# Earlier FFN prefetch through a rearranged SBUF overlay, with the start-up order of the gathers, rope and mixing rearranged

A Trainium2 kernel in raw Bass, reviewed for correctness before it was run.

## The reference

~~~python
import numpy as np
import jax
import jax.numpy as jnp
def _softmax(x, axis=-1):
    return jax.nn.softmax(x, axis=axis)
def _gelu(x):
    return jax.nn.gelu(x, approximate=True)
def _silu(x):
    return jax.nn.silu(x)
def _sigmoid(x):
    return jax.nn.sigmoid(x)
def _layernorm(x, axis=-1, eps=1e-05):
    m = jnp.mean(x, axis=axis, keepdims=True)
    v = jnp.var(x, axis=axis, keepdims=True)
    return (x - m) / jnp.sqrt(v + eps)
def _scatter_add(tgt, idx, src, axis=0):
    return tgt.at[idx].add(src)
def _segment_sum(src, seg, n):
    return jax.ops.segment_sum(src, seg, n)
kernel_name = 'mk_adaln_attn_ffn_d1_seqx_r4_b85a25'
def setup_inputs(seed: int=0):
    np.random.seed(seed)
    _w = jnp.asarray
    def _rec_inputs():
        import jax
        import jax.numpy as jnp
        _rk = jax.random.key(seed)
        x = -7.109e-05 + 0.9999 * jax.random.normal(jax.random.fold_in(_rk, 1), (64, 64, 512), jnp.float32)
        _lenS = 64 - jax.random.randint(jax.random.fold_in(_rk, 7), (64,), 0, max(1, 64 // 4) + 1, jnp.int32)
        _lenS2 = 64 - jax.random.randint(jax.random.fold_in(_rk, 8), (64,), 0, max(1, 64 // 4) + 1, jnp.int32)
        itok_B_1_198 = jax.random.randint(jax.random.fold_in(_rk, 11), (64,), 1, 199, jnp.int32)
        itok_B_0_6 = jax.random.randint(jax.random.fold_in(_rk, 12), (64,), 0, 7, jnp.int32)
        return (x, itok_B_1_198, itok_B_0_6)
    x, itok_B_1_198, itok_B_0_6 = _rec_inputs()
    def _L0_cond_setup():
        import jax, jax.numpy as jnp
        import numpy as np
        B, C, T = (128, 64, 512)
        S, D = (200, 64)
        key = jax.random.key(seed)
        k1, k2, k3 = jax.random.split(key, 3)
        x = jax.random.normal(k1, (B, C, T), dtype=jnp.float32)
        conditions = jax.random.randint(k2, (B,), 0, S, dtype=jnp.int64)
        weights = jax.random.normal(k3, (S, C, D), dtype=jnp.float32) / jnp.sqrt(jnp.float32(C))
        return {'x': x, 'conditions': conditions, 'weights': weights}
    _L0_cond_all = _L0_cond_setup()
    _L0_cond_in = {k: v for k, v in _L0_cond_all.items() if k in ('weights',)}
    del _L0_cond_all
    def _L0_attn_setup():
        import jax, jax.numpy as jnp
        import numpy as np
        import math
        HIDDEN = 512
        NUM_HEADS = 16
        NUM_KV_HEADS = 8
        HEAD_DIM = HIDDEN // NUM_HEADS
        ROPE_THETA = 1000000.0
        SPARSITY_RATIO = 0.5
        VISION_SPARSITY_RATIO = 0.4
        BATCH = 2
        SEQ = 512
        def rotate_half(x):
            h = x.shape[-1] // 2
            return jnp.concatenate([-x[..., h:], x[..., :h]], axis=-1)
        key = jax.random.key(seed)
        ks = jax.random.split(key, 12)
        s = 1.0 / math.sqrt(HIDDEN)
        return {'hidden_states': jax.random.normal(ks[0], (BATCH, SEQ, HIDDEN), jnp.float32), 'Wq': jax.random.normal(ks[1], (HIDDEN, NUM_HEADS * HEAD_DIM), jnp.float32) * s, 'bq': jax.random.normal(ks[2], (NUM_HEADS * HEAD_DIM,), jnp.float32) * 0.01, 'Wk': jax.random.normal(ks[3], (HIDDEN, NUM_KV_HEADS * HEAD_DIM), jnp.float32) * s, 'bk': jax.random.normal(ks[4], (NUM_KV_HEADS * HEAD_DIM,), jnp.float32) * 0.01, 'Wv': jax.random.normal(ks[5], (HIDDEN, NUM_KV_HEADS * HEAD_DIM), jnp.float32) * s, 'bv': jax.random.normal(ks[6], (NUM_KV_HEADS * HEAD_DIM,), jnp.float32) * 0.01, 'Wo': jax.random.normal(ks[7], (NUM_HEADS * HEAD_DIM, HIDDEN), jnp.float32) * s, 'bo': jax.random.normal(ks[8], (HIDDEN,), jnp.float32) * 0.01, 'Wr': jax.random.normal(ks[9], (HIDDEN, NUM_HEADS), jnp.float32) * s, 'br': jax.random.normal(ks[10], (NUM_HEADS,), jnp.float32) * 0.01}
    _L0_attn_all = _L0_attn_setup()
    _L0_attn_in = {k: v for k, v in _L0_attn_all.items() if k in ('Wq', 'bq', 'Wk', 'bk', 'Wv', 'bv', 'Wo', 'bo', 'Wr', 'br')}
    del _L0_attn_all
    def _L0_cond2_setup():
        import jax, jax.numpy as jnp
        import numpy as np
        B, T, D_IN, D_OUT = (16, 512, 512, 512)
        N_ADAPTERS, RANK = (8, 16)
        key = jax.random.key(seed)
        k_x, k_w, k_a, k_b, k_s, k_idx = jax.random.split(key, 6)
        x = jax.random.normal(k_x, (B, T, D_IN), dtype=jnp.float32)
        W = jax.random.normal(k_w, (D_OUT, D_IN), dtype=jnp.float32) * (1.0 / np.sqrt(D_IN))
        A = jax.random.normal(k_a, (N_ADAPTERS, RANK, D_IN), dtype=jnp.float32) * 0.02
        Bm = jax.random.normal(k_b, (N_ADAPTERS, D_OUT, RANK), dtype=jnp.float32) * 0.02
        scalings = jnp.ones((N_ADAPTERS,), dtype=jnp.float32)
        adapter_idx = jax.random.randint(k_idx, (B,), 0, N_ADAPTERS, dtype=jnp.int32)
        return {'x': x, 'W': W, 'A': A, 'Bm': Bm, 'scalings': scalings, 'adapter_idx': adapter_idx}
    _L0_cond2_all = _L0_cond2_setup()
    _L0_cond2_in = {k: v for k, v in _L0_cond2_all.items() if k in ('W', 'A', 'Bm', 'scalings')}
    del _L0_cond2_all
    def _L0_ffn_setup():
        import jax, jax.numpy as jnp
        import numpy as np
        BLOCK_SIZE = 32
        HIDDEN_SIZE = 512
        MLP_DIM = 4096
        NVFP4_LUT = jnp.array([0.0, 0.5, 1.0, 1.5, 2.0, 3.0, 4.0, 6.0, 0.0, -0.5, -1.0, -1.5, -2.0, -3.0, -4.0, -6.0], dtype=jnp.float32)
        def dequant_nvfp4(W_packed, scales, block=BLOCK_SIZE):
            N = W_packed.shape[0]
            low = W_packed & 15
            high = W_packed >> 4 & 15
            idx = jnp.stack([low, high], axis=-1).reshape(N, -1)
            vals = NVFP4_LUT[idx]
            K = vals.shape[1]
            vals = vals.reshape(N, K // block, block) * scales[:, :, None]
            return vals.reshape(N, K)
        key = jax.random.key(seed)
        ks = jax.random.split(key, 7)
        x = jax.random.normal(ks[0], (4, 32, HIDDEN_SIZE), dtype=jnp.float32)
        gate_W_packed = jax.random.randint(ks[1], (MLP_DIM, HIDDEN_SIZE // 2), 0, 64, dtype=jnp.int32)
        gate_scales = jax.random.uniform(ks[2], (MLP_DIM, HIDDEN_SIZE // BLOCK_SIZE), dtype=jnp.float32) * 0.1 + 0.001
        up_W_packed = jax.random.randint(ks[3], (MLP_DIM, HIDDEN_SIZE // 2), 0, 64, dtype=jnp.int32)
        up_scales = jax.random.uniform(ks[4], (MLP_DIM, HIDDEN_SIZE // BLOCK_SIZE), dtype=jnp.float32) * 0.1 + 0.001
        down_W_packed = jax.random.randint(ks[5], (HIDDEN_SIZE, MLP_DIM // 2), 0, 64, dtype=jnp.int32)
        down_scales = jax.random.uniform(ks[6], (HIDDEN_SIZE, MLP_DIM // BLOCK_SIZE), dtype=jnp.float32) * 0.1 + 0.001
        return {'x': x, 'gate_W_packed': gate_W_packed, 'gate_scales': gate_scales, 'up_W_packed': up_W_packed, 'up_scales': up_scales, 'down_W_packed': down_W_packed, 'down_scales': down_scales}
    _L0_ffn_all = _L0_ffn_setup()
    _L0_ffn_in = {k: v for k, v in _L0_ffn_all.items() if k in ('gate_W_packed', 'gate_scales', 'up_W_packed', 'up_scales', 'down_W_packed', 'down_scales')}
    del _L0_ffn_all
    return {'x': x, 'itok_B_1_198': itok_B_1_198, 'itok_B_0_6': itok_B_0_6, 'L0_cond_weights': _L0_cond_in['weights'], 'L0_attn_Wq': _L0_attn_in['Wq'], 'L0_attn_bq': _L0_attn_in['bq'], 'L0_attn_Wk': _L0_attn_in['Wk'], 'L0_attn_bk': _L0_attn_in['bk'], 'L0_attn_Wv': _L0_attn_in['Wv'], 'L0_attn_bv': _L0_attn_in['bv'], 'L0_attn_Wo': _L0_attn_in['Wo'], 'L0_attn_bo': _L0_attn_in['bo'], 'L0_attn_Wr': _L0_attn_in['Wr'], 'L0_attn_br': _L0_attn_in['br'], 'L0_cond2_W': _L0_cond2_in['W'], 'L0_cond2_A': _L0_cond2_in['A'], 'L0_cond2_Bm': _L0_cond2_in['Bm'], 'L0_cond2_scalings': _L0_cond2_in['scalings'], 'L0_ffn_gate_W_packed': _L0_ffn_in['gate_W_packed'], 'L0_ffn_gate_scales': _L0_ffn_in['gate_scales'], 'L0_ffn_up_W_packed': _L0_ffn_in['up_W_packed'], 'L0_ffn_up_scales': _L0_ffn_in['up_scales'], 'L0_ffn_down_W_packed': _L0_ffn_in['down_W_packed'], 'L0_ffn_down_scales': _L0_ffn_in['down_scales']}
def reference(x, itok_B_1_198, itok_B_0_6, L0_cond_weights, L0_attn_Wq, L0_attn_bq, L0_attn_Wk, L0_attn_bk, L0_attn_Wv, L0_attn_bv, L0_attn_Wo, L0_attn_bo, L0_attn_Wr, L0_attn_br, L0_cond2_W, L0_cond2_A, L0_cond2_Bm, L0_cond2_scalings, L0_ffn_gate_W_packed, L0_ffn_gate_scales, L0_ffn_up_W_packed, L0_ffn_up_scales, L0_ffn_down_W_packed, L0_ffn_down_scales):
    import jax
    import jax.numpy as jnp
    def _L0_cond_ref(x, conditions, weights):
        import jax, jax.numpy as jnp
        import numpy as np
        B, C, T = (128, 64, 512)
        S, D = (200, 64)
        w = weights[conditions]
        return jnp.einsum('bct,bcd->bdt', x, w)
    def _L0_attn_ref(hidden_states, Wq, bq, Wk, bk, Wv, bv, Wo, bo, Wr, br):
        import jax, jax.numpy as jnp
        import numpy as np
        import math
        HIDDEN = 512
        NUM_HEADS = 16
        NUM_KV_HEADS = 8
        HEAD_DIM = HIDDEN // NUM_HEADS
        ROPE_THETA = 1000000.0
        SPARSITY_RATIO = 0.5
        VISION_SPARSITY_RATIO = 0.4
        BATCH = 2
        SEQ = 512
        def rotate_half(x):
            h = x.shape[-1] // 2
            return jnp.concatenate([-x[..., h:], x[..., :h]], axis=-1)
        bsz, q_len, _ = hidden_states.shape
        q = (hidden_states @ Wq + bq).reshape(bsz, q_len, NUM_HEADS, HEAD_DIM).transpose(0, 2, 1, 3)
        k = (hidden_states @ Wk + bk).reshape(bsz, q_len, NUM_KV_HEADS, HEAD_DIM).transpose(0, 2, 1, 3)
        v = (hidden_states @ Wv + bv).reshape(bsz, q_len, NUM_KV_HEADS, HEAD_DIM).transpose(0, 2, 1, 3)
        pos = jnp.arange(q_len, dtype=jnp.float32)
        inv_freq = 1.0 / ROPE_THETA ** (jnp.arange(0, HEAD_DIM, 2, dtype=jnp.float32) / HEAD_DIM)
        freqs = pos[:, None] * inv_freq[None, :]
        emb = jnp.concatenate([freqs, freqs], axis=-1)
        cos = jnp.cos(emb)[None, None, :, :]
        sin = jnp.sin(emb)[None, None, :, :]
        q = q * cos + rotate_half(q) * sin
        k = k * cos + rotate_half(k) * sin
        n_rep = NUM_HEADS // NUM_KV_HEADS
        k = jnp.repeat(k, n_rep, axis=1)
        v = jnp.repeat(v, n_rep, axis=1)
        routing = jax.nn.sigmoid(hidden_states @ Wr + br).transpose(0, 2, 1)
        ratio = VISION_SPARSITY_RATIO if q_len > 128 else SPARSITY_RATIO
        topk = max(1, min(int(q_len * ratio), q_len))
        _, idx = jax.lax.top_k(routing, topk)
        mask = jax.vmap(jax.vmap(lambda i: jnp.zeros((q_len,), bool).at[i].set(True)))(idx)
        scores = jnp.einsum('bhqd,bhkd->bhqk', q, k) / math.sqrt(HEAD_DIM)
        sparse = jnp.where(mask[:, :, None, :], scores, -jnp.inf)
        probs = jax.nn.softmax(sparse.astype(jnp.float32), axis=-1).astype(q.dtype)
        out = jnp.einsum('bhqk,bhkd->bhqd', probs, v)
        out = out.transpose(0, 2, 1, 3).reshape(bsz, q_len, NUM_HEADS * HEAD_DIM)
        return out @ Wo + bo
    def _L0_cond2_ref(x, W, A, Bm, scalings, adapter_idx):
        import jax, jax.numpy as jnp
        import numpy as np
        B, T, D_IN, D_OUT = (16, 512, 512, 512)
        N_ADAPTERS, RANK = (8, 16)
        H = jnp.einsum('btd,od->bto', x, W)
        A_b = A[adapter_idx]
        B_b = Bm[adapter_idx]
        s_b = scalings[adapter_idx]
        xa = jnp.einsum('btd,brd->btr', x, A_b)
        delta = jnp.einsum('btr,bor->bto', xa, B_b)
        delta = jax.lax.stop_gradient(delta * s_b[:, None, None])
        return H + delta
    def _L0_ffn_ref(x, gate_W_packed, gate_scales, up_W_packed, up_scales, down_W_packed, down_scales):
        import jax, jax.numpy as jnp
        import numpy as np
        BLOCK_SIZE = 32
        HIDDEN_SIZE = 512
        MLP_DIM = 4096
        NVFP4_LUT = jnp.array([0.0, 0.5, 1.0, 1.5, 2.0, 3.0, 4.0, 6.0, 0.0, -0.5, -1.0, -1.5, -2.0, -3.0, -4.0, -6.0], dtype=jnp.float32)
        def dequant_nvfp4(W_packed, scales, block=BLOCK_SIZE):
            N = W_packed.shape[0]
            low = W_packed & 15
            high = W_packed >> 4 & 15
            idx = jnp.stack([low, high], axis=-1).reshape(N, -1)
            vals = NVFP4_LUT[idx]
            K = vals.shape[1]
            vals = vals.reshape(N, K // block, block) * scales[:, :, None]
            return vals.reshape(N, K)
        B, S, H = x.shape
        xt = x.reshape(B * S, H)
        Wg = dequant_nvfp4(gate_W_packed, gate_scales)
        Wu = dequant_nvfp4(up_W_packed, up_scales)
        Wd = dequant_nvfp4(down_W_packed, down_scales)
        gate = jnp.einsum('th,nh->tn', xt, Wg)
        up = jnp.einsum('th,nh->tn', xt, Wu)
        gelu = jnp.tanh(0.7978845608028654 * (gate + 0.044715 * gate ** 3)) * gate * 0.5 + gate * 0.5
        inter = gelu * up
        out = jnp.einsum('tn,hn->th', inter, Wd)
        return out.reshape(B, S, H)
    x = x + _L0_attn_ref(_L0_cond_ref(x, itok_B_1_198, L0_cond_weights), L0_attn_Wq, L0_attn_bq, L0_attn_Wk, L0_attn_bk, L0_attn_Wv, L0_attn_bv, L0_attn_Wo, L0_attn_bo, L0_attn_Wr, L0_attn_br)
    x = x + _L0_ffn_ref(_L0_cond2_ref(x, L0_cond2_W, L0_cond2_A, L0_cond2_Bm, L0_cond2_scalings, itok_B_0_6), L0_ffn_gate_W_packed, L0_ffn_gate_scales, L0_ffn_up_W_packed, L0_ffn_up_scales, L0_ffn_down_W_packed, L0_ffn_down_scales)
    return x
_drawn_inputs = setup_inputs
def setup_inputs(seed=0):
    import zlib
    import numpy as np
    out = dict(_drawn_inputs(seed))
    spreads = {'L0_cond2_scalings': (1.0, 0.6)}
    factors = {'L0_attn_bq': 8.0, 'L0_attn_bk': 39.088, 'L0_attn_bv': 5.378, 'L0_attn_bo': 7.645}
    for name, (base, spread) in spreads.items():
        noise = np.random.default_rng([zlib.crc32(name.encode()), seed]).standard_normal(out[name].shape)
        drawn = base * np.exp(spread * noise) if base else spread * noise
        out[name] = jnp.asarray(drawn.astype(out[name].dtype))
    for name, factor in factors.items():
        out[name] = (out[name] * factor).astype(out[name].dtype)
    return out
~~~

## The kernel before

This version passed the check below.

Parts that the change does not touch are left out, as marked.

~~~python
from contextlib import ExitStack
import numpy as np
import concourse.bass as bass
from concourse import mybir
F32 = mybir.dt.float32
F32R = mybir.dt.float32r
I32 = mybir.dt.int32
U32 = mybir.dt.uint32
BF16 = mybir.dt.bfloat16
ALU = mybir.AluOpType
ACT = mybir.ActivationFunctionType
AX_X = mybir.AxisListType.X
P = 128
HEADS, KV_HEADS, HD = 16, 8, 32
ROPE_THETA = 1000000.0
RANK, ADAPTERS = 16, 8
TOK = 256
TILE = 512
SIGMOID_ONE = 24 * float(np.log(2.0))
SIGMOID_ZERO = -88.72
PICKED = -1.0e30
MASKED = -1.0e30
GELU_CUBIC = 0.044715
GELU_SCALE = 0.7978845608028654
HI, LO = 0, 1
def split_product(passes):
    return [(HI, HI), (HI, LO), (LO, HI)]
THREE = split_product(3)
def build(nc, a, out):
    B, C, D = a["x"].shape
    NCP = a["gate_packed"].shape[0]
    KC = D // P
    NB = TOK // C
    NP = NB // 2
    NT = B // NB
    NF = B * C // TILE
    NQ = TILE // P
    GB = 4
    NG = NCP // GB
    NS = 2 * GB
    TOPK = C // 2
    assert D == TILE and C == 64 and NCP >= 2 * GB and NT % 2 == 0 and NF >= 4 and NCP == 2 * NF and NT == 2 * NF
    ATT_SCALE = HD ** -0.5
    h_scr = nc.dram_tensor("h_scratch", (NF, P, KC, 2, TILE), F32, kind="Internal").ap()
    w_scr = nc.dram_tensor("w_scratch", (NCP, P, 3, 2, 2, 512), F32, kind="Internal").ap()
    z_scr = nc.dram_tensor("z_scratch", (NT, NB, HEADS, C), F32, kind="Internal").ap()
    m_scr = nc.dram_tensor("m_scratch", (NT, NB, HEADS, C), BF16, kind="Internal").ap()
# ... lines 48 to 51 left out
    with ExitStack() as ctx:
        def sem(name):
            return ctx.enter_context(nc.semaphore(name))
        def sb_in(stack):
            return lambda name, shape, dt: stack.enter_context(nc.sbuf_tensor(name, shape, dt))
        def ps_in(stack):
            return lambda name, shape, dt: stack.enter_context(nc.psum_tensor(name, shape, dt))
# ... lines 59 to 61 left out
        magnitude = sb("magnitude", [P, 512], I32)
        signed_scale = sb("signed_scale", [P, 2, 512], I32)
        lut_line = sb("lut_line", [P, 512], F32)
        lut_v = sb("lut_v", [P, 2, 512], F32)
        w_parts = sb("w_parts", [P, 2, 2, 512], F32R)
        with ExitStack() as token_stage:
            sb = sb_in(token_stage)
            ps = ps_in(token_stage)
            wq = sb("wq", [P, 2, KC, 512], F32R)
            wk = sb("wk", [P, 2, KC, 256], F32R)
            wv = sb("wv", [P, 2, KC, 256], F32R)
            wo = sb("wo", [P, 2, KC, 512], F32R)
            w2 = sb("w2", [P, 2, KC, 512], F32R)
            wr = sb("wr", [P, 2, KC, HEADS], F32R)
            wa = sb("wa", [P, 2, KC, P], F32R)
            wb = sb("wb", [P, 2, 512], F32R)
            bq = sb("bq", [P, 4], F32)
            bk = sb("bk", [P, 2], F32)
            bv = sb("bv", [P, 256], F32)
            bo = sb("bo", [P, 512], F32)
            br = sb("br", [HEADS, 1], F32)
            cos = sb("cos", [P, C], F32)
            sin = sb("sin", [P, C], F32)
            identity = sb("identity", [P, P], F32)
            batch_rows = sb("batch_rows", [2 * NB, NB, P], BF16)
            columns = sb("columns", [P, 2], F32)
            adapter_of = sb("adapter_of", [P, B], I32)
            adapter_scale = sb("adapter_scale", [P, 1], F32)
            adapter_mask = sb("adapter_mask", [P, B], F32)
            cond_of = sb("cond_of", [P, B // 2], I32)
            cond_row = sb("cond_row", [P, B // 2], U32)
            mix = sb("mix", [P, B // 2, C], F32)
            mix_tile = sb("mix_tile", [P, 2, NP, 2, C], F32)
            x_in = sb("x_in", [P, 2, NP, D], F32)
            x1 = sb("x1", [P, NP, D], F32)
            hs = sb("hs", [P, 2, KC, TOK], F32R)
            z_rows = sb("z_rows", [NB * HEADS, C], F32)
            rank = sb("rank", [NB * HEADS, C], F32)
            top8 = sb("top8", [NB * HEADS, 8], F32)
            key_bias = sb("key_bias", [NB * HEADS, C], BF16)
            bias_rows = sb("bias_rows", [2 * NB, KV_HEADS * C], BF16)
            rope_in = sb("rope_in", [P, 2, 2, TOK], F32)
            rope_sin = sb("rope_sin", [P, 2, TOK], F32)
            q_parts = sb("q_parts", [P, 2, 2, NB, 2, C], F32R)
            k_diagonal = sb("k_diagonal", [P, 2, NB, 2, 4, C], F32R)
            v_sb = sb("v_sb", [P, NP, KV_HEADS, HD], F32)
            with ExitStack() as staging:
                w_stage = sb_in(staging)("w_stage", [P, 2, KC, 512], F32)
                batch_rows_f = sb_in(staging)("batch_rows_f", [2 * NB, NB, P], F32)
            probs = sb("probs", [P, NP, KV_HEADS, 2, C], F32)
            probsT = sb("probsT", [P, KV_HEADS, P], F32)
            attnT = sb("attnT", [P, 2, KC, P], F32R)
            row_max = sb("row_max", [P, NP, 2, KV_HEADS], F32)
            row_sum = sb("row_sum", [P, NP, 2, KV_HEADS], F32)
            row_inv = sb("row_inv", [P, NP, 2, KV_HEADS], F32)
            x1T = sb("x1T", [P, 2, KC, TOK], F32R)
            xa = sb("xa", [P, TOK], F32)
            z_sb = xa[0:HEADS, :]
            k_whole = sb("k_whole", [P, 2, TOK], F32R)
            xa_parts = sb("xa_parts", [P, 2, TOK], F32R)
            h_out = sb("h_out", [P, 2, 2, TOK], F32R)
            proj = [ps(f"proj{i}", [P, 512], F32) for i in range(2)]
            scores = [ps(f"scores{q}", [P, 2, KV_HEADS, C], F32) for q in range(NP)]
            pT = [bank[:].rearrange("p b (h e) c -> p (b h) (e c)", e=2) for bank in scores]
            pv = ps("pv", [P, 2, 2, 2, C], F32)
            turn = ps("turn", [P, KC, P], F32)
        with ExitStack() as ffn_stage:
            sb = sb_in(ffn_stage)
            ps = ps_in(ffn_stage)
            w_slot = [sb(f"w_slot{k}", [P, 3, 2, 2, 512], F32R) for k in range(GB)]
            h_in = [sb(f"h_in{k}", [P, KC, 2, TILE], F32R) for k in range(2)]
            acc = [sb(f"acc{k}", [P, NQ, D], F32) for k in range(2)]
            gate_sq = sb("gate_sq", [P, TILE], F32)
            gate_in = sb("gate_in", [P, TILE], F32)
            gate_tanh = sb("gate_tanh", [P, TILE], F32)
            gate_val = sb("gate_val", [P, TILE], F32)
            inter = sb("inter", [P, TILE], F32)
            inter_parts = sb("inter_parts", [P, 2, 2, TILE], F32R)
            down = [ps(f"down{i}", [P, D], F32) for i in range(NQ)]
            gate = [ps(f"gate{i}", [P, TILE], F32) for i in range(2)]
            up = [ps(f"up{i}", [P, TILE], F32) for i in range(2)]
        index_ld = sem("index_ld")
        const_ld = sem("const_ld")
        const_made = sem("const_made")
        cond_row_ready = sem("cond_row_ready")
        gather_first, gather_rest = sem("gather_first"), sem("gather_rest")
        raw_ld = [sem("raw_ld0"), sem("raw_ld1")]
        raw_hi, raw_lo = sem("raw_hi"), sem("raw_lo")
        mix_cleared, mix_ready = sem("mix_cleared"), sem("mix_ready")
        scores_full, pv_step = sem("scores_full"), sem("pv_step")
        x_ld = [sem("x_ld0"), sem("x_ld1")]
        proj_full = [sem("proj_full0"), sem("proj_full1")]
# ... lines 154 to 185 left out
        TAIL = ["xa", "h0", "h1", "h2", "h3"]
        BODY = ["v0", "v1", "o0", "o1"]
        HEAD = ["hs0", "hs1", "hs2", "hs3", "z", "k0", "k1", "q0", "q1", "q2", "q3"]
        USES = ["v0", "v1", "xa", "h0", "h1", "hs0", "hs1", "hs2", "hs3", "z", "k0", "k1", "h2", "h3", "o0",
                "q0", "q1", "q2", "q3", "o1"]
        BANK = {name: n % 2 for n, name in enumerate(USES)}
        ROPE = ("k0", "k1", "q0", "q1", "q2", "q3")
        PRIMED = 1
        FIRST, AHEAD, BEHIND = 0, "ahead", "behind"
# ... lines 195 to 209 left out
        def full_wait(eng, it, name):
            eng.wait_ge(proj_full[BANK[name]], uses_before(it, name) + 1)
            return proj[BANK[name]]
        def evacuated(eng, it, name):
            eng.wait_ge(proj_free[BANK[name]], uses_before(it, name) + 1 + PRIMED)
        RAW = [("wr", wr, HEADS), ("wk", wk, 256), ("wq", wq, 512), ("wv", wv, 256),
               ("wo", wo, 512), ("w2", w2, 512), ("wa", wa, P), ("wb", wb, None)]
        SPLIT = {name: j + 1 for j, (name, _, _) in enumerate(RAW)}
        N_CONST = 11
# ... lines 219 to 227 left out
        def _(sp):
# ... lines 229 to 236 left out
            def load_raw(j):
                name, _, cols = RAW[j]
                if j >= 2:
                    sp.wait_ge(raw_lo, j - 1)
                sp.dma_start(raw_views(j)[0], a[name] if cols is None else a[name].rearrange("(k p) n -> p k n", p=P)).then_inc(raw_ld[j % 2], 16)
            load_raw(0)
            load_raw(1)
# ... lines 244 to 267 left out
            def tail(it, f, half, chunks=range(KC)):
                for n in chunks:
                    evacuated(sp, it, f"h{n}")
                    passed()
                    sp.dma_start(h_scr[f, :, n, :, half * TOK:(half + 1) * TOK], h_out[:, n % 2].bitcast(F32)).then_inc(h_stored[n % 2], 16)
            def iteration(it, f, par, more_x=True):
                t = it
                if more_x:
                    sp.wait_ge(residual_ready, t + 1)
                    passed()
                    sp.dma_start(x_in[:, par], x_v[t + 2]).then_inc(x_ld[par], 16)
                last = isinstance(it, int) and it == NT - 1
                if f is not None:
                    tail(it, f, 1 - par, (0, 1))
                if not last:
                    route(it, t + 1)
                if f is not None:
                    tail(it, f, 1 - par, (2, 3))
                if not last:
                    bias(t + 1)
                evacuated(sp, it, "o0")
                passed()
                evacuated(sp, it, "o1")
                passed()
                sp.dma_start(x1_v[t], x1[:]).then_inc(x1_stored, 16)
            route(AHEAD, 0)
            load_raw(4)
            load_raw(5)
            bias(0)
            load_raw(6)
            load_raw(7)
            iteration(0, None, 0)
            with sp.Fori(0, NT // 2 - 2) as n:
                iteration(n * 2 + 1, n, 1)
                iteration(n * 2 + 2, n, 0)
            iteration(NT - 3, NF - 2, 1)
            iteration(NT - 2, NF - 2, 0, more_x=False)
            evacuated(sp, NT - 2, "q3")
            for q in w_stored:
                sp.wait_ge(q, 48)
            sp.dma_start(w_slot[0][:].bitcast(F32), w_scr[0]).then_inc(slot_ld[0], 16)
            iteration(NT - 1, NF - 1, 1, more_x=False)
            tail(BEHIND, NF - 1, 1)
            for q in h_stored:
                sp.wait_ge(q, NT * (KC // 2) * 16 + PRIMED)
            sp.wait_ge(x1_stored, NT * 16 + PRIMED)
            def load_slot(g, k):
                sp.dma_start(w_slot[k][:].bitcast(F32), w_scr[g * GB + k]).then_inc(slot_ld[k], 16)
            def load_tile(s, par):
                sp.dma_start(h_in[par][:].bitcast(F32), h_scr[s]).then_inc(h_ld[par], 16)
            def load_acc(s, par):
                sp.dma_start(acc[par][:], out_tiles[s]).then_inc(acc_ld[par], 16)
            load_tile(0, 0)
            for q in w_stored:
                sp.wait_ge(q, GB * 48)
            for k in range(1, GB):
                load_slot(0, k)
            load_acc(0, 0)
            load_tile(1, 1)
            load_acc(1, 1)
            def store(i, s, par):
                sp.wait_ge(acc_added, (i + 1) * NQ)
                passed()
                sp.dma_start(out_tiles[s], acc[par][:]).then_inc(acc_stored[par], 16)
            def step(pair, i, s_before, s_next):
                sp.wait_ge(down_done, i * (NS - 1) - 1)
                passed()
                load_tile(s_next, 1)
                store(i - 1, s_before, 1)
                sp.wait_ge(acc_stored[1], pair * 16)
                passed()
                load_acc(s_next, 1)
            NPAIR = NF // 2
            def pair_body(g, p, first=False, last_of_group=False, very_last=False):
                pair = g * NPAIR + p
                i0 = pair * 2
                s0 = p * 2
# ... lines 345 to 366 left out
                else:
                    store(i1 - 1, s0, 0)
                sp.wait_ge(acc_stored[0], (pair + 1) * 16)
                passed()
                load_acc(s_next, 0)
# ... lines 372 to 375 left out
            def group(g, last_group):
                if isinstance(g, int) and g == 0:
                    pair_body(0, 0, first=True)
                else:
                    pair_body(g, 0)
                if NPAIR > 2:
# ... lines 382 to 385 left out
            if NG > 2:
                with sp.Fori(1, NG - 1) as g:
                    group(g, False)
            group(NG - 1, True)
            i_last = NG * NF - 1
            sp.wait_ge(acc_added, (i_last + 1) * NQ)
            sp.dma_start(out_tiles[NF - 1], acc[1][:]).then_inc(acc_stored[1], 16)
            sp.wait_ge(acc_stored[0], NG * NPAIR * 16)
            sp.wait_ge(acc_stored[1], NG * NPAIR * 16)
        @block.gpsimd
        def _(pool):
            pool.sem_inc(w_step, PRIMED)
            pool.memset(k_diagonal[:].bitcast(F32), 0.0).then_inc(k_cleared, 1)
            def passed():
                pool.sem_inc(pool_passed, 1)
            def load_packed(c, m):
                name = ("gate", "up", "down")[m]
                pool.dma_start(packed[:, m, :], a[name + "_packed"][c]).then_inc(packed_ld[m], 16)
                if m < 2:
                    for k in range(2):
                        pool.dma_start(scales[:, m, k * 256:(k + 1) * 256],
                                       a[name + "_scales"][c, 8 * k:8 * k + 8, :].unsqueeze(1).to_broadcast([8, 16, 256])).then_inc(packed_ld[m], 16)
                else:
                    pool.dma_start(scales[:, m, :], a[name + "_scales"][c].unsqueeze(1).to_broadcast([8, 16, 512])).then_inc(packed_ld[m], 16)
            pool.wait_ge(cond_row_ready, 1)
            for q in range(B // 2):
                pool.indirect_dma_start(mix[:, q, :], None, cond_rows, bass.IndirectOffsetOnAxis(ap=cond_row[:, q:q + 1], axis=0)) \
                    .then_inc(gather_first if q < NP else gather_rest, 16)
            for m in range(3):
                load_packed(0, m)
            def weight_block(c, k, last):
                m, nib = k // 2, k % 2
                par = k % 2
                pool.wait_ge(dq_step, c * 36 + 6 * k + 6)
                pool.tensor_tensor(lut_v[:, par, :], lut_v[:, par, :], signed_scale[:, par, :].bitcast(F32), ALU.mult).then_inc(w_used, 1)
                if nib == 1 and not last:
                    load_packed(c + 1, m)
                if k >= 2:
                    pool.wait_ge(w_stored[par], (c * 3 + m) * 16)
                    passed()
                pool.wait_ge(w_used, c * 6 + k + 1)
                passed()
                pool.tensor_copy(w_parts[:, par, HI, :], lut_v[:, par, :]).then_inc(w_step, 1)
                pool.wait_ge(w_step, c * 12 + 2 * k + 1 + PRIMED)
                pool.tensor_tensor(w_parts[:, par, LO, :], lut_v[:, par, :], w_parts[:, par, HI, :].bitcast(F32), ALU.subtract).then_inc(w_step, 1)
                pool.wait_ge(w_step, c * 12 + 2 * k + 2 + PRIMED)
                passed()
                pool.dma_start(w_scr[c, :, m, nib], w_parts[:, par].bitcast(F32)).then_inc(w_stored[par], 16)
                if k == 5:
                    for q in w_stored:
# ... lines 436 to 444 left out
            def iteration(t, par, c, k0, do_head=True):
                pool.wait_ge(x1_stored, t * 16 + PRIMED)
                passed()
                pool.wait_ge(turn_used, t * NP + PRIMED)
                passed()
                for q in range(NP):
                    ins = pool.tensor_tensor(x1[:, q, :], x_in[:, par, q, :], bo[:], ALU.add)
                ins.then_inc(residual_ready, 1)
                weight_block(c, k0, False)
                if do_head:
                    k_low(t + 1)
                weight_block(c, k0 + 1, False)
                if do_head:
                    q_low(t + 1)
                weight_block(c, k0 + 2, False)
            pool.wait_ge(const_ld, N_CONST * 16)
            pool.wait_ge(x_ld[0], 16)
            k_low(0)
            q_low(0)
            iteration(0, 0, 0, 0)
            with pool.Fori(0, NT // 2 - 1) as n:
                iteration(n * 2 + 1, 1, n, 3)
                iteration(n * 2 + 2, 0, n + 1, 0)
            iteration(NT - 1, 1, NT // 2 - 1, 3, do_head=False)
            with pool.Fori(NF, NCP - 1) as c:
                for k in range(6):
                    weight_block(c, k, False)
            for k in range(6):
                weight_block(NCP - 1, k, True)
            for q in w_stored:
                pool.wait_ge(q, NCP * 48)
        @block.tensor
        def _(pe):
            def passed():
                pe.sem_inc(pe_passed, 1)
            def ready(it, name):
                pe.wait_ge(proj_free[BANK[name]], uses_before(it, name) + PRIMED)
                return proj[BANK[name]], proj_full[BANK[name]]
            def products(out_ap, pairs, start=True, stop=True):
                for n, (lhsT, rhs) in enumerate(pairs):
                    ins = pe.matmul(out_ap, lhsT, rhs, start=(start and n == 0), stop=(stop and n == len(pairs) - 1))
                return ins
            def mixing(it, t, tt, par, chunks):
                pe.wait_ge(x_ld[par], (tt + 1) * 16)
                pe.wait_ge(mix_ready, t * 2 + 2)
# ... lines 490 to 507 left out
            def score(t, q):
# ... lines 509 to 513 left out
                for b in range(2):
                    for gc in range(2):
                        for i, j in THREE:
                            ins = pe.matmul(scores[q][:, b, 4 * gc:4 * gc + 4, :].rearrange("p g c -> p (g c)"),
                                            q_parts[:, i, gc, 2 * q + b].rearrange("p r c -> p (r c)"),
                                            k_diagonal[:, j, 2 * q + b, gc].rearrange("p g c -> p (g c)"),
                                            start=False, stop=(gc == 1 and (i, j) == THREE[-1]), skip_group_check=True)
                ins.then_inc(scores_full, 1)
            def turn_probs(t, q):
                pe.wait_ge(probs_ready, t * NP + q + 1)
# ... lines 524 to 526 left out
            def attend(it, t, q):
                pe.wait_ge(pT_used, t * NP + q + 1)
                pe.wait_ge(pv_used, t * NP + q + PRIMED)
                evacuated(pe, it, f"v{q}")
                passed()
                for b in range(2):
# ... lines 533 to 536 left out
                    for g in range(KV_HEADS):
                        gc, i = g // 4, g % 4
                        ins = pe.matmul(pv[32 * i:32 * i + 32, gc, :, b, :], v_sb[rows, q, g, :], probsT[rows, g, :],
                                        start=True, stop=True, tile_position=(b * C, 32 * i))
                    ins.then_inc(pv_step if b == 0 else pv_full, 1)
            def turn_rows(it, t, q):
                evacuated(pe, it, f"o{q}")
                pe.wait_ge(turn_used, t * NP + q + PRIMED)
                for c in range(KC):
                    ins = pe.transpose(turn[:, c, :], x1[:, q, c * P:(c + 1) * P], identity[:])
                ins.then_inc(turn_full, 1)
            def out_proj(it, t, q):
                bank, done = ready(it, f"o{q}")
                pe.wait_ge(pv_used, t * NP + q + 1 + PRIMED)
                products(bank[:], [(attnT[:, i, c, :], wo[:, j, c, :]) for c in range(KC) for i, j in THREE]).then_inc(done, 1)
            def adapter_ranks(it, t):
                bank, done = ready(it, "xa")
                pe.wait_ge(turn_used, (t + 1) * NP + PRIMED)
                products(bank[:, 0:TOK], [(wa[:, i, c, :], x1T[:, j, c, :]) for c in range(KC) for i, j in THREE]).then_inc(done, 1)
            def hidden_main(it, n):
# ... lines 557 to 571 left out
            def iteration(t, par, tt_next, do_tail=True, do_head=True):
# ... lines 573 to 599 left out
                if do_tail:
                    hidden_rest(it)
                if not do_tail:
                    pe.wait_ge(raw_lo, SPLIT["wo"])
                out_proj(it, t, 0)
                attend(it, t, 1)
                if do_head:
                    for n in range(4):
                        project(it, f"q{n}", wq)
                turn_rows(it, t, 0)
                out_proj(it, t, 1)
                turn_rows(it, t, 1)
            pe.wait_ge(const_made, 1)
            mixing(AHEAD, 0, 0, 0, range(KC))
            pe.wait_ge(raw_lo, SPLIT["wr"])
            routing(AHEAD)
            pe.wait_ge(raw_lo, SPLIT["wk"])
            for name in ("k0", "k1"):
                project(AHEAD, name, wk)
            pe.wait_ge(raw_lo, SPLIT["wq"])
            for name in ("q0", "q1", "q2", "q3"):
                project(AHEAD, name, wq)
            iteration(0, 0, 0, do_tail=False)
            pe.wait_ge(raw_lo, len(RAW))
            with pe.Fori(0, NT // 2 - 1) as n:
                iteration(n * 2 + 1, 1, n + 1)
                iteration(n * 2 + 2, 0, n + 1)
            iteration(NT - 1, 1, 0, do_head=False)
            adapter_ranks(BEHIND, NT - 1)
            hidden_first(BEHIND, NT - 1)
            hidden_rest(BEHIND)
            def gate_up(i, g, pair, j, par, first):
                k, nib_n = j // 2, j % 2
                if j == 0:
                    pe.wait_ge(h_ld[par], (pair + 1) * 16)
                if j % 2 == 0:
                    pe.wait_ge(slot_ld[k], (g + 1) * 16)
                if j >= 2 or not first:
                    pe.wait_ge(inter_done, i * NS + j - 1)
                for m, bank, done in ((0, gate, gate_full), (1, up, up_full)):
                    pairs = [(w_slot[k][:, m, nib, u, c * 256 + nib_n * P:c * 256 + (nib_n + 1) * P], h_in[par][:, 2 * c + nib, v, :])
                             for c in range(2) for nib in range(2) for u, v in THREE]
                    products(bank[j % 2][:], pairs).then_inc(done[j % 2], 1)
            def down_step(i, j, first=False):
                k, nib_n = j // 2, j % 2
                pe.wait_ge(inter_ready, i * NS + j + 1)
                for tc in range(NQ):
                    if j == 0 and not first:
                        pe.wait_ge(acc_added, (i - 1) * NQ + tc + 1)
                    for m, (u, v) in enumerate(THREE):
# ... lines 650 to 653 left out
                if j < NS - 1:
                    ins.then_inc(down_done, 1)
            def ffn_tile(g, pair, par, first=False):
                i = pair * 2 + par
                for j in range(NS):
# ... lines 659 to 663 left out
            NPAIR = NF // 2
# ... lines 665 to 676 left out
        def _(act):
# ... lines 678 to 681 left out
            def mix_diagonal(t, par):
                for b in range(2):
                    rows = slice(b * C, (b + 1) * C)
                    act.activation(mix_tile[rows, par, :, b, :], mix[rows, bass.ds(t * NP, NP), :], ACT.Copy).then_inc(mix_ready, 1)
            def mixed(it, chunks):
                for c in chunks:
                    bank = full_wait(act, it, f"hs{c}")
                    act.activation(hs[:, HI, c, :], bank[:, 0:TOK], ACT.Copy).then_inc(hs_hi, 1)
            def logits(it):
                bank = full_wait(act, it, "z")
                act.activation(z_sb, bank[0:HEADS, 0:TOK], ACT.Identity, bias=br[:, 0:1]).then_inc(proj_free[BANK["z"]], 1)
            def rope_bias(it, t, c):
                name = ROPE[c]
                bank = full_wait(act, it, name)
# ... lines 696 to 730 left out
            def hidden(it, t, n):
                bank = full_wait(act, it, f"h{n}")
                act.wait_ge(h_stored[n % 2], (t * (KC // 2) + n // 2) * 16 + PRIMED)
                act.activation(h_out[:, n % 2, HI, :], bank[:, 0:TOK], ACT.Copy).then_inc(h_hi, 1)
            def iteration(t, par, do_tail=True, do_head=True):
# ... lines 736 to 772 left out
            act.wait_ge(mix_cleared, 1)
            act.wait_ge(gather_first, NP * 16)
            mix_diagonal(0, 0)
            split(0)
            split(1)
            mixed(AHEAD, range(KC))
            act.wait_ge(const_ld, N_CONST * 16)
            logits(AHEAD)
            split(2)
            rope_bias(AHEAD, 0, 0)
            rope_bias(AHEAD, 0, 1)
            split(3)
            act.wait_ge(k_cleared, 1)
            k_high(0)
            k_place(0)
            for c in range(2, 6):
                rope_bias(AHEAD, 0, c)
            q_high(0, 0)
            q_high(0, 1)
            for j in range(4, len(RAW)):
                split(j)
            act.wait_ge(gather_rest, (B // 2 - NP) * 16)
            iteration(0, 0, do_tail=False)
            with act.Fori(0, NT // 2 - 1) as n:
                iteration(n * 2 + 1, 1)
                iteration(n * 2 + 2, 0)
            iteration(NT - 1, 1, do_head=False)
            ranks(BEHIND)
            for n in range(KC):
                hidden(BEHIND, NT - 1, n)
            def ffn_tile(i, first=False):
                for j in range(NS):
                    b = j % 2
# ... lines 806 to 821 left out
        def _(dve):
# ... lines 823 to 826 left out
            dve.wait_ge(index_ld, 48)
            dve.tensor_scalar(cond_row[:], cond_of[:], float(C), columns[:, 0:1], ALU.mult, ALU.add).then_inc(cond_row_ready, 1)
            dve.memset(mix_tile[:], 0.0).then_inc(mix_cleared, 1)
            def dequantise(c, k, halves=(0, 1)):
# ... lines 831 to 833 left out
                if 0 in halves:
                    if nib == 0:
                        dve.wait_ge(packed_ld[m], (c + 1) * (48 if m < 2 else 32))
                    if not (isinstance(c, int) and c == 0 and k == 0):
                        dve.wait_ge(dq_step, base)
                    if k >= 2 or not (isinstance(c, int) and c == 0):
                        dve.wait_ge(w_step, c * 12 + 2 * k - 2 + PRIMED)
                    dve.tensor_scalar(magnitude[:], packed[:, m, :], 4 * nib, 7, ALU.logical_shift_right, ALU.bitwise_and).then_inc(dq_step, 1)
                    dve.tensor_scalar(sign, packed[:, m, :], 28 - 4 * nib, -2 ** 31, ALU.logical_shift_left, ALU.bitwise_and).then_inc(dq_step, 1)
# ... lines 843 to 855 left out
            def mixed(t, chunks):
                for c in chunks:
                    name = f"hs{c}"
                    dve.wait_ge(hs_hi, t * KC + c + 1)
                    dve.tensor_tensor(hs[:, LO, c, :], proj[BANK[name]][:, 0:TOK], hs[:, HI, c, :].bitcast(F32), ALU.subtract) \
                       .then_inc(proj_free[BANK[name]], 1)
            def rope(it, t, n):
                values = rope_in[:, n % 2]
                def by_position(buf):
# ... lines 865 to 873 left out
                dve.wait_ge(rope_step, s0 + 1)
                dve.tensor_tensor(by_position(values), by_position(values), cos[:].unsqueeze(1).to_broadcast([P, 2 * NB, C]), ALU.mult).then_inc(rope_step, 1)
                dve.tensor_tensor(by_position(rope_sin[:]), by_position(rope_sin[:]), sin[:].unsqueeze(1).to_broadcast([P, 2 * NB, C]), ALU.mult).then_inc(rope_step, 1)
                dve.wait_ge(rope_step, s0 + 3)
                dve.tensor_tensor(values, values, rope_sin[:], ALU.add).then_inc(rope_done, 1)
# ... lines 879 to 899 left out
            def softmax_shift(t, q):
                dve.wait_ge(scores_full, t * NP + q + 1)
                dve.tensor_reduce(row_max[:, q], scores[q][:], AX_X, ALU.max).then_inc(scores_max, 1)
                dve.wait_ge(scores_max, t * NP + q + 1)
# ... lines 904 to 927 left out
            def mask_ranks(it, t):
                bank = full_wait(dve, it, "xa")
                dve.tensor_tensor(xa[:].rearrange("p (b c) -> p b c", c=C), bank[:, 0:TOK].rearrange("p (b c) -> p b c", c=C),
                                  adapter_mask[:, bass.ds(t * NB, NB)].unsqueeze(2).to_broadcast([P, NB, C]), ALU.mult).then_inc(proj_free[BANK["xa"]], 1)
            def ranks_low(t):
                dve.wait_ge(xa_hi, t + 1)
# ... lines 934 to 938 left out
            def iteration(t, c, k0, before, do_tail=True, do_head=True):
# ... lines 940 to 976 left out
                if do_head:
                    rope(it, t + 1, 1)
                rows_low(t, 0)
                add_residual(it, t, 1)
                if do_head:
                    rope(it, t + 1, 2)
                    q_low(t + 1)
                rows_low(t, 1)
            split(0)
            split(1)
            dve.wait_ge(const_ld, N_CONST * 16)
            dve.tensor_copy(batch_rows[:], batch_rows_f[:])
            dve.tensor_scalar(adapter_mask[:], adapter_of[:], columns[:, 1:2], adapter_scale[:, 0:1],
                              ALU.is_equal, ALU.mult).then_inc(const_made, 1)
            mixed(0, range(KC))
            split(2)
            rope(AHEAD, 0, 0)
            split(3)
            top_keys(0)
            for n in (1, 2):
                rope(AHEAD, 0, n)
            q_low(0)
            for j in range(4, len(RAW)):
                split(j)
            iteration(0, 0, 0, None, do_tail=False)
            with dve.Fori(0, NT // 2 - 1) as n:
                iteration(n * 2 + 1, n, 3, (n, 2))
                iteration(n * 2 + 2, n + 1, 0, (n, 5))
            iteration(NT - 1, NT // 2 - 1, 3, (NT // 2 - 1, 2), do_head=False)
            dequantise(NT // 2 - 1, 5, (1,))
            mask_ranks(BEHIND, NT - 1)
            ranks_low(NT - 1)
            for n in range(KC):
                hidden(NT - 1, n)
            def add_down(i, pair, par):
                dve.wait_ge(acc_ld[par], (pair + 1) * 16)
                for tc in range(NQ):
                    dve.wait_ge(down_full, i * NQ + tc + 1)
                    dve.tensor_tensor(acc[par][:, tc, :], down[tc][:], acc[par][:, tc, :], ALU.add).then_inc(acc_added, 1)
            def ffn_tile(pair, par, first=False, block_c=None):
                i = pair * 2 + par
                for j in range(NS):
                    b = j % 2
                    n = i * NS + j + 1
                    dve.wait_ge(sq_done, n)
                    dve.scalar_tensor_tensor(gate_in[:], gate_sq[:], 1.0 / GELU_CUBIC, gate[b][:], ALU.add, ALU.mult).then_inc(gin_done, 1)
                    if block_c is not None and j < 6:
                        dequantise(block_c, j)
                    if j == 2 and not first:
                        add_down(i - 1, pair - 1 if par == 0 else pair, 1 - par)
                    dve.wait_ge(tanh_done, n)
                    dve.scalar_tensor_tensor(gate_val[:], gate_tanh[:], 1.0, gate[b][:], ALU.add, ALU.mult).then_inc(gval_done, 1)
                    dve.wait_ge(gval_done, n)
                    dve.wait_ge(up_full[b], i * (NS // 2) + j // 2 + 1)
                    dve.scalar_tensor_tensor(inter[:], gate_val[:], 0.5, up[b][:], ALU.mult, ALU.mult).then_inc(inter_done, 1)
                    dve.wait_ge(inter_hi, n)
                    dve.tensor_tensor(inter_parts[:, b, LO, :], inter[:], inter_parts[:, b, HI, :].bitcast(F32), ALU.subtract).then_inc(inter_ready, 1)
            NPAIR = NF // 2
            ffn_tile(0, 0, first=True, block_c=NF)
            ffn_tile(0, 1, block_c=NF + 1)
            with dve.Fori(1, NPAIR) as p:
                ffn_tile(p, 0, block_c=p * 2 + NF)
                ffn_tile(p, 1, block_c=p * 2 + NF + 1)
            with dve.Fori(NPAIR, NG * NPAIR) as p:
                ffn_tile(p, 0)
                ffn_tile(p, 1)
            add_down(NG * NF - 1, NG * NPAIR - 1, 1)
def rope_tables(C):
    inv_freq = (1.0 / ROPE_THETA ** (np.arange(0, HD, 2, dtype=np.float32) / HD)).astype(np.float32)
# ... lines 1046 to 1049 left out
    return np.ascontiguousarray(np.tile(cos.T, (4, 1))), np.ascontiguousarray(np.tile(sin.T, (4, 1)))
def kernel(**inputs):
# ... lines 1052 to 1058 left out
    B, C, D = x.shape
    MLP = get("L0_ffn_gate_W_packed").shape[0]
    NCP = MLP // 256
    NB = TOK // C
# ... lines 1063 to 1115 left out
    for name, v in arrays.items():
        v = np.ascontiguousarray(v)
        given["in_" + name] = v
        aps[name] = nc.dram_tensor("in_" + name, v.shape, mybir.dt.from_np(v.dtype), kind="ExternalInput").ap()
    out = nc.dram_tensor("out_0", (B, C, D), mybir.dt.float32, kind="ExternalOutput").ap()
# ... lines 1121 to 1124 left out
~~~

## The change

The change shortens the hand-over from the token stage to the FFN stage. `k_diagonal` now sits right after `wo`, so that `h_in[0]` overlays it exactly and the first hidden tile can load once the last scores are done, with `w_slot[1]` following once the last output projection is out. At the start, Pool issues only the gathers needed first and spreads the rest between its other work, while PE, ACT and DVE run their first mixing and rope steps sooner. In the FFN, DVE adds the finished down product before it dequantises the next block.

~~~diff
--- before.py
+++ after.py
@@ -70,8 +70,9 @@
             wq = sb("wq", [P, 2, KC, 512], F32R)
             wk = sb("wk", [P, 2, KC, 256], F32R)
             wv = sb("wv", [P, 2, KC, 256], F32R)
             wo = sb("wo", [P, 2, KC, 512], F32R)
+            k_diagonal = sb("k_diagonal", [P, 2, NB, 2, 4, C], F32R)
             w2 = sb("w2", [P, 2, KC, 512], F32R)
             wr = sb("wr", [P, 2, KC, HEADS], F32R)
             wa = sb("wa", [P, 2, KC, P], F32R)
             wb = sb("wb", [P, 2, 512], F32R)
@@ -102,9 +103,8 @@
             bias_rows = sb("bias_rows", [2 * NB, KV_HEADS * C], BF16)
             rope_in = sb("rope_in", [P, 2, 2, TOK], F32)
             rope_sin = sb("rope_sin", [P, 2, TOK], F32)
             q_parts = sb("q_parts", [P, 2, 2, NB, 2, C], F32R)
-            k_diagonal = sb("k_diagonal", [P, 2, NB, 2, 4, C], F32R)
             v_sb = sb("v_sb", [P, NP, KV_HEADS, HD], F32)
             with ExitStack() as staging:
                 w_stage = sb_in(staging)("w_stage", [P, 2, KC, 512], F32)
                 batch_rows_f = sb_in(staging)("batch_rows_f", [2 * NB, NB, P], F32)
@@ -127,10 +127,16 @@
             turn = ps("turn", [P, KC, P], F32)
         with ExitStack() as ffn_stage:
             sb = sb_in(ffn_stage)
             ps = ps_in(ffn_stage)
-            w_slot = [sb(f"w_slot{k}", [P, 3, 2, 2, 512], F32R) for k in range(GB)]
-            h_in = [sb(f"h_in{k}", [P, KC, 2, TILE], F32R) for k in range(2)]
+            def weight_slot(k):
+                return sb(f"w_slot{k}", [P, 3, 2, 2, 512], F32R)
+            def tile_in(k):
+                return sb(f"h_in{k}", [P, KC, 2, TILE], F32R)
+            first_slots = [weight_slot(0), weight_slot(1)]
+            first_tile = tile_in(0)
+            w_slot = first_slots + [weight_slot(k) for k in range(2, GB)]
+            h_in = [first_tile, tile_in(1)]
             acc = [sb(f"acc{k}", [P, NQ, D], F32) for k in range(2)]
             gate_sq = sb("gate_sq", [P, TILE], F32)
             gate_in = sb("gate_in", [P, TILE], F32)
             gate_tanh = sb("gate_tanh", [P, TILE], F32)
@@ -289,8 +295,12 @@
                 passed()
                 evacuated(sp, it, "o1")
                 passed()
                 sp.dma_start(x1_v[t], x1[:]).then_inc(x1_stored, 16)
+            def load_slot(g, k):
+                sp.dma_start(w_slot[k][:].bitcast(F32), w_scr[g * GB + k]).then_inc(slot_ld[k], 16)
+            def load_tile(s, par):
+                sp.dma_start(h_in[par][:].bitcast(F32), h_scr[s]).then_inc(h_ld[par], 16)
             route(AHEAD, 0)
             load_raw(4)
             load_raw(5)
             bias(0)
@@ -304,24 +314,26 @@
             iteration(NT - 2, NF - 2, 0, more_x=False)
             evacuated(sp, NT - 2, "q3")
             for q in w_stored:
                 sp.wait_ge(q, 48)
-            sp.dma_start(w_slot[0][:].bitcast(F32), w_scr[0]).then_inc(slot_ld[0], 16)
+            load_slot(0, 0)
+            sp.wait_ge(scores_full, NT * NP)
+            for q in h_stored:
+                sp.wait_ge(q, KC * 16 + PRIMED)
+            load_tile(0, 0)
             iteration(NT - 1, NF - 1, 1, more_x=False)
+            for q in w_stored:
+                sp.wait_ge(q, 2 * 48)
+            load_slot(0, 1)
             tail(BEHIND, NF - 1, 1)
             for q in h_stored:
                 sp.wait_ge(q, NT * (KC // 2) * 16 + PRIMED)
             sp.wait_ge(x1_stored, NT * 16 + PRIMED)
-            def load_slot(g, k):
-                sp.dma_start(w_slot[k][:].bitcast(F32), w_scr[g * GB + k]).then_inc(slot_ld[k], 16)
-            def load_tile(s, par):
-                sp.dma_start(h_in[par][:].bitcast(F32), h_scr[s]).then_inc(h_ld[par], 16)
             def load_acc(s, par):
                 sp.dma_start(acc[par][:], out_tiles[s]).then_inc(acc_ld[par], 16)
-            load_tile(0, 0)
             for q in w_stored:
                 sp.wait_ge(q, GB * 48)
-            for k in range(1, GB):
+            for k in range(2, GB):
                 load_slot(0, k)
             load_acc(0, 0)
             load_tile(1, 1)
             load_acc(1, 1)
@@ -394,9 +406,8 @@
             sp.wait_ge(acc_stored[1], NG * NPAIR * 16)
         @block.gpsimd
         def _(pool):
             pool.sem_inc(w_step, PRIMED)
-            pool.memset(k_diagonal[:].bitcast(F32), 0.0).then_inc(k_cleared, 1)
             def passed():
                 pool.sem_inc(pool_passed, 1)
             def load_packed(c, m):
                 name = ("gate", "up", "down")[m]
@@ -407,13 +418,14 @@
                                        a[name + "_scales"][c, 8 * k:8 * k + 8, :].unsqueeze(1).to_broadcast([8, 16, 256])).then_inc(packed_ld[m], 16)
                 else:
                     pool.dma_start(scales[:, m, :], a[name + "_scales"][c].unsqueeze(1).to_broadcast([8, 16, 512])).then_inc(packed_ld[m], 16)
             pool.wait_ge(cond_row_ready, 1)
-            for q in range(B // 2):
-                pool.indirect_dma_start(mix[:, q, :], None, cond_rows, bass.IndirectOffsetOnAxis(ap=cond_row[:, q:q + 1], axis=0)) \
-                    .then_inc(gather_first if q < NP else gather_rest, 16)
-            for m in range(3):
-                load_packed(0, m)
+            def gather(pairs):
+                for q in pairs:
+                    pool.indirect_dma_start(mix[:, q, :], None, cond_rows, bass.IndirectOffsetOnAxis(ap=cond_row[:, q:q + 1], axis=0)) \
+                        .then_inc(gather_first if q < NP else gather_rest, 16)
+            gather(range(NP))
+            pool.memset(k_diagonal[:].bitcast(F32), 0.0).then_inc(k_cleared, 1)
             def weight_block(c, k, last):
                 m, nib = k // 2, k % 2
                 par = k % 2
                 pool.wait_ge(dq_step, c * 36 + 6 * k + 6)
@@ -458,10 +470,15 @@
                     q_low(t + 1)
                 weight_block(c, k0 + 2, False)
             pool.wait_ge(const_ld, N_CONST * 16)
             pool.wait_ge(x_ld[0], 16)
+            gather(range(NP, B // 4))
             k_low(0)
+            gather(range(B // 4, B // 4 + 2))
             q_low(0)
+            gather(range(B // 4 + 2, B // 2))
+            for m in range(3):
+                load_packed(0, m)
             iteration(0, 0, 0, 0)
             with pool.Fori(0, NT // 2 - 1) as n:
                 iteration(n * 2 + 1, 1, n, 3)
                 iteration(n * 2 + 2, 0, n + 1, 0)
@@ -608,10 +625,10 @@
                         project(it, f"q{n}", wq)
                 turn_rows(it, t, 0)
                 out_proj(it, t, 1)
                 turn_rows(it, t, 1)
+            mixing(AHEAD, 0, 0, 0, range(KC))
             pe.wait_ge(const_made, 1)
-            mixing(AHEAD, 0, 0, 0, range(KC))
             pe.wait_ge(raw_lo, SPLIT["wr"])
             routing(AHEAD)
             pe.wait_ge(raw_lo, SPLIT["wk"])
             for name in ("k0", "k1"):
@@ -627,8 +644,10 @@
             iteration(NT - 1, 1, 0, do_head=False)
             adapter_ranks(BEHIND, NT - 1)
             hidden_first(BEHIND, NT - 1)
             hidden_rest(BEHIND)
+            for name in ("h2", "h3"):
+                evacuated(pe, BEHIND, name)
             def gate_up(i, g, pair, j, par, first):
                 k, nib_n = j // 2, j % 2
                 if j == 0:
                     pe.wait_ge(h_ld[par], (pair + 1) * 16)
@@ -783,12 +802,14 @@
             rope_bias(AHEAD, 0, 1)
             split(3)
             act.wait_ge(k_cleared, 1)
             k_high(0)
+            rope_bias(AHEAD, 0, 2)
+            rope_bias(AHEAD, 0, 3)
             k_place(0)
-            for c in range(2, 6):
-                rope_bias(AHEAD, 0, c)
             q_high(0, 0)
+            rope_bias(AHEAD, 0, 4)
+            rope_bias(AHEAD, 0, 5)
             q_high(0, 1)
             for j in range(4, len(RAW)):
                 split(j)
             act.wait_ge(gather_rest, (B // 2 - NP) * 16)
@@ -991,11 +1012,11 @@
             mixed(0, range(KC))
             split(2)
             rope(AHEAD, 0, 0)
             split(3)
+            rope(AHEAD, 0, 1)
             top_keys(0)
-            for n in (1, 2):
-                rope(AHEAD, 0, n)
+            rope(AHEAD, 0, 2)
             q_low(0)
             for j in range(4, len(RAW)):
                 split(j)
             iteration(0, 0, 0, None, do_tail=False)
@@ -1019,12 +1040,12 @@
                     b = j % 2
                     n = i * NS + j + 1
                     dve.wait_ge(sq_done, n)
                     dve.scalar_tensor_tensor(gate_in[:], gate_sq[:], 1.0 / GELU_CUBIC, gate[b][:], ALU.add, ALU.mult).then_inc(gin_done, 1)
+                    if j == 2 and not first:
+                        add_down(i - 1, pair - 1 if par == 0 else pair, 1 - par)
                     if block_c is not None and j < 6:
                         dequantise(block_c, j)
-                    if j == 2 and not first:
-                        add_down(i - 1, pair - 1 if par == 0 else pair, 1 - par)
                     dve.wait_ge(tanh_done, n)
                     dve.scalar_tensor_tensor(gate_val[:], gate_tanh[:], 1.0, gate[b][:], ALU.add, ALU.mult).then_inc(gval_done, 1)
                     dve.wait_ge(gval_done, n)
                     dve.wait_ge(up_full[b], i * (NS // 2) + j // 2 + 1)
~~~

## The check

The check is the build for the chip, then a run in the instruction-level simulator with its race detector on. The run must end, and the outputs must be finite and agree with the reference within bounds. The ways it can end:

A. it passes
B. a data race: two accesses to the same memory (SBUF, PSUM or DRAM) that nothing orders, a PSUM bank conflict among them
C. a semaphore race: a wait that different increments can meet, or an increment or clear that is not ordered with a wait and can change what the wait sees
D. deadlock or hang: instructions wait on each other for ever, whether the build finds the cycle, the simulator stops, or the run times out
E. NaN or inf turns up in an output or on the way
F. wrong values: finite, but they differ from the reference by more than the check allows
G. a read of memory that was never written or still holds another tile's data, or an access out of bounds
H. the build refuses the kernel: no space, an operand or instruction that the hardware rules do not allow, or a check of the builder such as low-precision accumulation
I. the chip stops the program with an error

## The review, before the run

**Overlay (KiB per partition).** Both stages start at one base.
- Token stage: `wq` 0–16, `wk` 16–24, `wv` 24–32, `wo` 32–48, `k_diagonal` 48–64 (2·4·2·4·64 words), `w2` 64–80.
- FFN stage: `w_slot0` 0–24, `w_slot1` 24–48, `h_in0` 48–64, `w_slot2` 64–88, `w_slot3` 88–112, `h_in1` 112–128, `acc` 128–144, gate scratch and `inter_parts` 144–162.
- The three early loads cover exactly `wq`+`wk`, `wv`+`wo` and `k_diagonal`.

**`h_in[0]` over `k_diagonal`.** `sp.wait_ge(scores_full, NT * NP)` is 32, the number of score calls. PE waits for the K writers before scoring, so they are ordered transitively. The last `iteration` has `do_head=False`, so nothing rewrites K.

The DRAM source `h_scr[0]` needs two halves, each with two stores per semaphore: 4·16+1 = `KC * 16 + PRIMED`. Later stores cannot fill that count, because ACT waits for the previous store on the same semaphore before it rewrites `h_out`.

**Deadlock on that wait.** SP now stops before the stores of its iteration 15. PE's visible tail from `hidden_rest` on contains no score, and attend 1 needs scores 1 turned already, so both scores precede h2/h3. Chunks h0/h1 need only stores issued in SP iteration 14. The first chunk needing an iteration-15 store is h2, so there is no cycle.

**`w_slot[1]`.** The load follows `evacuated(sp, it, "o1")`, which implies the last `wo` matmul. `wv` was used earlier, and the BEHIND work uses `wa`, `w2` and `wb`. `2 * 48` covers blocks 0 and 1, and Pool chains its stores per parity.

**Lost gating, the place deserving least trust.** `h_ld[0]` used to hold PE until every store had landed; now the FFN can start before that.
- PSUM: down0/1 are proj0/1, down2/3 are scores0, gate is scores1, and up is pv and turn. The new `evacuated(pe, BEHIND, name)` for h2/h3 closes the proj banks. `pT_used`, `pv_used` and `turn_used` were already waited on for both halves of t=15.
- SBUF: scratch at 144–162 covers `probs`, `probsT`, `attnT`, the row statistics and part of `x1T` (about 158–166). All are consumed by PE, or ordered before PE, ahead of `gate_full`.
- `h_out`, still read by DMA, lies near 171–175, outside every FFN buffer. `x1` lies near 112–116, under `h_in[1]`, which still loads after the `x1_stored` wait.
- Slots 2 and 3 and `acc` also load after the full waits, when `w2`, `wb`, `mix` and `x_in` are dead.

**Start-up.**
- Gathers cover 0–1, 2–15, 16–17 and 18–31, so `gather_rest` still gets 30·16. ACT waits for that only after `q_high(0, 1)`, while Pool needs only ACT's earlier K and Q work.
- ACT waits for `k_cleared` before `k_high`, so the later memset is ordered.
- `rope_bias` 2 and 3 use the other half of `rope_in`, which has no earlier reader at t=0. 4 and 5 reuse half 0 and still follow `k_place(0)`. Proj bank order is unchanged.
- DVE's `rope(AHEAD, 0, 1)` needs only q0/q1, already enabled by split 2; `top_keys(0)` shares no visible buffer with it.
- PE mixing reads `x_in` and `mix_tile`, guarded by `x_ld` and `mix_ready`. `const_made` still precedes routing.
- `load_packed(0, m)` precedes Pool's iteration 0, and the DVE dequantise waits on `packed_ld`.

**DVE FFN order.** `add_down(i - 1)` needs down results that depend on earlier `inter_ready`, not on `dequantise(block_c, 2)`. The first eight weight blocks come from the token stage, so group 0 waits on no block dequantised behind it. Arithmetic is unchanged.

**Residual doubt.** The bodies of `k_low`, `k_place` and `rope_bias`, and the order at the start of the iterations, are not shown.

Chances: A 87%, B 5%, C 2%, D 3%, E 0.5%, F 1%, G 0.5%, H 0.7%, I 0.3%.

Forecast: A

## The result

The version passed the check.

## Which parts matter

Each of these was run through the same check:

- the change without its part at lines 308 to 398 (from `sp.dma_start(w_slot[0][:].bitcast(F32), w_scr[0]).then_inc(slot_ld[0],`) of the kernel before: failed with a data race ("RaceCondition: Single-core race (core 0) / WRITE(k_diagonal) without proper synchronization with prior op WRITE(k_diagonal) which is Pool instruction #5, but this WRITE is only synchronized with Pool instructions through #4. / Prior Instruction I-862 :  PL Memset out=[dt.float32@k_diagonal_set:[[4096, 128], [1, 4096]]] mode=Const constant=0  update:S[k_cleared]++1")
- the change without its part at lines 411 to 464 (from `for q in range(B // 2):`) of the kernel before: deadlocked ("DeadlockException: Deadlock detected! / simulate(): machine quiescent with 42 timeline(s) still parked — deadlock: /   core 0 I-1696: parked on DeviceAcquire { device: Engine { engine: PE, component: WAIT_STAGE }, role: OTHER, parts: DeviceParts { mask: 65535, mode: 0 } }")

## Why

The version holds because each earlier load stands behind waits for its destination and its source, and the move of one memset was made at both ends.

**The memset of `k_diagonal`.** `act.wait_ge(k_cleared, 1)` stands after ACT's `split(3)` and before `k_high(0)`. One increment must meet it, from the memset that is to finish. The change deletes the memset at the top of Pool's program and adds it after `gather(range(NP))`. Both runs with a part left out split this pair.

- Without the part at lines 308 to 398, the old memset stays and the new one is also there. The first increment already meets the wait. The tool names a prior `PL Memset` on `k_diagonal`, Pool instruction #5, with the later WRITE synchronised only through #4. The code makes the old memset the likely prior write and the new memset, which Pool issues with no wait on the old one, the likely later one; the message does not name the later writer.
- Without the part at lines 411 to 464, neither memset is left. No increment of `k_cleared` is visible, so ACT has no releaser at its wait before `k_high(0)`. The K scores that PE issues later depend on that work. The printed parked PE instruction, I-1696, fits as a follower; the message does not say which wait held it.

**`h_in[0]` over `k_diagonal`.** Per partition, `wq`, `wk`, `wv` and `wo` take 16+8+8+16 = 48 KiB, and two `w_slot` tiles also take 48. `k_diagonal` and `h_in[0]` are both 16 KiB, so they coincide. `sp.wait_ge(scores_full, NT * NP)` asks for 32, one for each score call, and the last iteration has `do_head=False`, so K is not written again. With `k_diagonal` left in its old place, the early load would have hit `w2`, which the final hidden projections still read (not run).

**`h_scr[0]` as source.** Tile 0 has two halves, each with two stores on each semaphore: 4·16 plus the primer, which is `KC * 16 + PRIMED`. ACT waits for the previous store on the same semaphore before it refills `h_out`, so a later store cannot fill the count.

**`w_slot[1]` over `wv` and `wo`.** Its load follows `iteration(NT - 1, NF - 1, 1, more_x=False)`, which waits `evacuated(sp, it, "o1")`; that follows the last `wo` matmul. `2 * 48` covers three stores per parity for blocks 0 and 1.

**Scratch and PSUM.** PE may now start the FFN before all hidden stores land. As far as the code shows, ACT and DVE write FFN scratch after PE's first gate results, which follow its own last token-stage reads. `h_out`, at about 171 to 175 KiB, lies beyond the FFN's 162.

**Not settled.** The first run restores the old SP loads together with the old memset, and stops on the memset. The second restores the old gathers and also loses the memset. So neither isolates the prefetch waits, the gather order or the rope order. Whether PE's new wait for h2 and h3 is needed was not run: the first `down_step` already waits for `inter_ready`, which DVE raises after its last `hidden` calls. Several helper bodies are left out above.

## On a chip

No chip run is shown, so neither correctness there nor any gain in time from the earlier loads is established. The Trainium skill's SBUF page says that descriptor writing for Pool-issued DMAs is locked out while VectorE runs in a two-port mode, so the spread gathers may land at other times than in the simulator; the code orders them by semaphores, not by timing.

## The review in hindsight

The forecast was right. The deciding step was the byte map of the overlay ("The three early loads cover exactly `wq`+`wk`, `wv`+`wo` and `k_diagonal`"), with the counts behind the waits: 32 for the scores, 4·16+1 for the hidden stores, 2·48 for the weight stores.

One step was thinner than its conclusion. "ACT waits for `k_cleared` before `k_high`, so the later memset is ordered" holds only because there is exactly one visible increment. The review did not say that the old memset is deleted. Of the runs with a part left out, the deadlock is explained by that count being none; the race is explained by the new memset following the old one on Pool with no wait on the old one. The deletion is plain in the change, so the conclusion stands.

The place it trusted least, the lost gating on `h_ld[0]`, passed in the full version but was isolated by no run. Its remark that the new PE wait "closes the proj banks" is true as far as it goes, but `inter_ready` appears to order those banks already.

## What to carry to other kernels

When an instruction that signals a semaphore is moved, count its increments in the finished program. Left in both places, the first copy can meet the wait while the second is still writing; left in neither, and with no other increment, the waiting engine is not released. When a load is brought forward into reused memory, map the bytes and check that waits order it after the old bytes' last readers and writers and after its source's writers. The Trainium skill's page "DMA: Bandwidth & Descriptors" warns that DMAs in flight on one semaphore can fill each other's counts, so check that they are chained or that the wait takes their total.
